# A change to a kernel

A Trainium2 kernel in Tile for eight cores. Each change is traced through the code before it is run; then its result is given, and at the end why.

## The inputs

From the reference program:

~~~python
kernel_name = 'mk_decoder_postln_d1_seqx_r4_7480cc'
~~~

The reference program's inputs, by name, type and shape, before any split over the cores:

~~~text
x: bfloat16 [16, 112, 512]
ctx_2048: bfloat16 [16, 375, 512]
L0_attn_gamma: bfloat16 [512]
L0_attn_beta: bfloat16 [512]
L0_attn_W1: bfloat16 [128, 512]
L0_attn_b1: bfloat16 [128]
L0_attn_W2: bfloat16 [64, 128]
L0_attn_b2: bfloat16 [64]
L0_attn_W3: bfloat16 [1, 64]
L0_attn_b3: bfloat16 [1]
L0_attn_Wqkv: bfloat16 [192, 512]
L0_attn_bqkv: bfloat16 [192]
L0_attn_Wout: bfloat16 [512, 64]
L0_attn_bout: bfloat16 [512]
L0_xattn_Wq: bfloat16 [512, 512]
L0_xattn_bq: bfloat16 [512]
L0_xattn_Wkv: bfloat16 [512, 1024]
L0_xattn_bkv: bfloat16 [1024]
L0_xattn_Wp: bfloat16 [512, 512]
L0_xattn_bp: bfloat16 [512]
L0_ffn_w1: bfloat16 [1408, 512]
L0_ffn_w2: bfloat16 [1408, 512]
L0_ffn_w3: bfloat16 [512, 1408]
~~~

## The kernel

This version passes the check below.

~~~python
import math
from itertools import chain
import concourse.bass as bass
import concourse.tile as tile
from concourse import mybir
from concourse.kernels.custom_comms.mesh import (
    tile_mesh_allgather_device,
    tile_mesh_alltoall_device,
)
A = mybir.AluOpType
F = mybir.ActivationFunctionType
X = mybir.AxisListType.X
XY = mybir.AxisListType.XY
BF = mybir.dt.bfloat16
F16 = mybir.dt.float16
F32 = mybir.dt.float32
RG = [list(range(8))]
ALL = ("core_a", "core_b", "hbm")
S = 112
D = 512
NK = 6000
KT = 125
NT = 48
NG = 12
KR = 36
NTOP = 11
QB = 128
HQ = 896
SENT = -3.0e38
E_SCALE = 32768.0
LN_E = math.log(E_SCALE)
def input_shard_spec():
    return {
        "x": (ALL, None, None),
        "ctx_2048": (ALL, None, None),
        "L0_ffn_w1": (ALL, None),
        "L0_ffn_w2": (ALL, None),
        "L0_ffn_w3": (None, ALL),
    }
def bf16_round(v):
    import numpy as np
    u = np.array([v], np.float32).view(np.uint32)
    u = ((u + 0x7FFF + ((u >> 16) & 1)) >> 16) << 16
    return float(u.astype(np.uint32).view(np.float32)[0])
def kernel(tc, ins, outs):
    from contextlib import ExitStack
    with ExitStack() as st:
        K(tc, ins, outs, st).run()
class K:
    def __init__(self, tc, ins, outs, st):
        self.tc, self.nc, self.ins, self.out = tc, tc.nc, ins, outs[0]
        pool = lambda name, bufs, **k: st.enter_context(tc.tile_pool(name=name, bufs=bufs, **k))
        ps = bass.MemoryType.PSUM
        self.c = pool("const", 1)
        self.w = pool("work", 2)
        self.sm = pool("small", 4)
        self.ep = pool("e16", 3)
        self.mx = pool("mx", 2, space=ps)
        self.ex = pool("ex", 3, space=ps)
        self.av = pool("av", 1, space=ps)
    def wide(self, name):
        return self.mx.tile([128, 2, 512], F32, name=name, tag="mx")
    def bank(self, name, dtype=F32):
        return self.ex.tile([128, 512 if dtype == F32 else 1024], dtype, name=name, tag="ex")
    def run(self):
        self.setup()
        self.loads()
        self.prep_l0()
        for _ in self.l0_front(0):
            pass
        self.prep_blocks()
        self.kv_front()
        for _ in self.l0_back(0):
            pass
        self.v_back()
        self.cross()
    def cross(self):
        lead, lag = 15, 2
        total = 14 * NG
        first = chain(self.ffn_weights(), self.l0_front(1), self.l0_back(1))
        second = None
        for s in range(-lead, total + lag):
            if 0 <= s < total:
                self.scores(s // NG, s % NG)
            a = s + lead
            if a < total:
                self.max_unit(a // NG, a % NG)
            v = s - lag
            if 0 <= v < total:
                self.attend(v // NG, v % NG)
                if v == 7 * NG - 1:
                    self.load_wp()
                    self.send_o(0)
                    second = self.tail(0)
            if s >= 0:
                next(first, None)
                if second is not None and s > 7 * NG + 12:
                    next(second, None)
        for rest in (first, second):
            for _ in rest:
                pass
        self.send_o(1)
        for _ in self.tail(1):
            pass
    def setup(self):
        nc, c = self.nc, self.c
        self.acc = self.av.tile([128, 4, 128], F32, name="acc")
        self.idf = c.tile([128, 128], F32, name="idf")
        nc.gpsimd.memset(self.idf[:], 1.0)
        nc.gpsimd.affine_select(
            out=self.idf[:], in_=self.idf[:], compare_op=A.is_equal, fill=0.0, base=0,
            pattern=[[-1, 128]], channel_multiplier=1,
        )
        self.idb = c.tile([128, 128], BF, name="idb")
        nc.vector.tensor_copy(self.idb[:], self.idf[:])
        self.nidb = c.tile([128, 128], BF, name="nidb")
        nc.vector.tensor_scalar(self.nidb[:], self.idf[:], -1.0, None, A.mult)
        self.offd = c.tile([128, 128], F32, name="offd")
        nc.vector.tensor_scalar(self.offd[:], self.idf[:], -1.0, 1.0, A.mult, A.add)
        self.onef = c.tile([128, 128], F32, name="onef")
        nc.vector.memset(self.onef[:], 1.0)
        self.oneb = c.tile([128, 128], BF, name="oneb")
        nc.vector.memset(self.oneb[:], 1.0)
        self.oneh = c.tile([128, 32], F16, name="oneh")
        nc.vector.memset(self.oneh[:], 1.0)
        self.mhalf = c.tile([128, 1], F32, name="mhalf")
        nc.vector.memset(self.mhalf[:], -0.5)
    def loads(self):
        nc, c, i = self.nc, self.c, self.ins
        self.x_sb = c.tile([S, 2, D], BF, name="x_sb")
        nc.sync.dma_start(self.x_sb[:], i["x"].rearrange("b s d -> s b d"))
        self.W1 = c.tile([128, D], BF, name="W1", tag="wm0")
        nc.sync.dma_start(self.W1[:], i["L0_attn_W1"][:, :])
        self.Wqkv = c.tile([128, 2, D], BF, name="Wqkv", tag="wm3")
        nc.sync.dma_start(self.Wqkv[:, 0], i["L0_attn_Wqkv"][0:128, :])
        nc.sync.dma_start(self.Wqkv[0:64, 1], i["L0_attn_Wqkv"][128:192, :])
        self.W2 = c.tile([64, 128], BF, name="W2")
        nc.sync.dma_start(self.W2[:], i["L0_attn_W2"][:, :])
        small = c.tile([128, 16], BF, name="small_b")
        nc.vector.memset(small[:], 0.0)
        col = lambda ap: ap.unsqueeze(1)
        nc.sync.dma_start(small[:, 0:4], i["L0_attn_gamma"].rearrange("(k p) -> p k", p=128))
        nc.sync.dma_start(small[:, 4:8], i["L0_attn_beta"].rearrange("(k p) -> p k", p=128))
        nc.sync.dma_start(small[:, 8:9], col(i["L0_attn_b1"][:]))
        nc.sync.dma_start(small[0:64, 9:10], col(i["L0_attn_b2"][:]))
        nc.sync.dma_start(small[64:128, 9:10], col(i["L0_attn_b2"][:]))
        nc.sync.dma_start(small[:, 12:13], i["L0_attn_b3"][:].unsqueeze(0).broadcast_to([128, 1]))
        nc.sync.dma_start(small[0:64, 13:14], i["L0_attn_W3"].rearrange("o g -> g o"))
        nc.sync.dma_start(small[64:128, 13:14], i["L0_attn_W3"].rearrange("o g -> g o"))
        self.smallf = c.tile([128, 16], F32, name="small_f")
        nc.vector.tensor_copy(self.smallf[:], small[:])
        self.small = small
        self.Wout = c.tile([128, 4, 64], BF, name="Wout")
        nc.sync.dma_start(self.Wout[:], i["L0_attn_Wout"].rearrange("(k p) c -> p k c", p=128))
        rows = c.tile([65, 1024], BF, name="rows")
        nc.sync.dma_start(rows[0:1, :], i["L0_xattn_bkv"][:].unsqueeze(0))
        nc.sync.dma_start(rows[32:33, 0:512], i["L0_xattn_bq"][:].unsqueeze(0))
        nc.sync.dma_start(rows[32:33, 512:1024], i["L0_xattn_bp"][:].unsqueeze(0))
        nc.sync.dma_start(rows[64:65, 0:512], i["L0_attn_bout"][:].unsqueeze(0))
        nc.sync.dma_start(rows[64:65, 512:704], i["L0_attn_bqkv"][:].unsqueeze(0))
        self.brow = {
            "bk": (0, rows[0:1, 0:512]), "bv": (0, rows[0:1, 512:1024]),
            "bq": (32, rows[32:33, 0:512]), "bp": (32, rows[32:33, 512:1024]),
            "bout": (64, rows[64:65, 0:512]), "bqkv": (64, rows[64:65, 512:704]),
        }
        big = c.tile([128, 8192], BF, name="big", tag="s16")
        self.cx = big[:KT, 0:3072].rearrange("p (t d) -> p t d", t=6)
        ctxr = i["ctx_2048"].rearrange("b s d -> (b s) d").rearrange("(t p) d -> p t d", p=KT)
        nc.sync.dma_start(self.cx[:, 0:3], ctxr[:, 0:3])
        nc.scalar.dma_start(self.cx[:, 3:6], ctxr[:, 3:6])
        self.Wkv = big[:, 3072:7168].rearrange("p (k c) -> p k c", k=4)
        wkv = i["L0_xattn_Wkv"].rearrange("(k p) c -> p k c", p=128)
        nc.scalar.dma_start(self.Wkv[:, :, 0:512], wkv[:, :, 0:512])
        nc.scalar.dma_start(self.Wkv[:, :, 512:1024], wkv[:, :, 512:1024])
        self.Wq = c.tile([128, 4, 512], BF, name="Wq")
        nc.sync.dma_start(self.Wq[:], i["L0_xattn_Wq"].rearrange("(k p) c -> p k c", p=128))
        self.w12 = c.tile([88, 2, 2, D], BF, name="w12", tag="w12")
        nc.sync.dma_start(self.w12[:, 0], i["L0_ffn_w1"].rearrange("(t p) d -> p t d", p=88))
        nc.sync.dma_start(self.w12[:, 1], i["L0_ffn_w2"].rearrange("(t p) d -> p t d", p=88))
        self.w3 = c.tile([128, 4, 176], BF, name="w3")
        nc.sync.dma_start(self.w3[:], i["L0_ffn_w3"].rearrange("(k p) h -> p k h", p=128))
    def bias(self, out, name, rows):
        p, row = self.brow[name]
        self.nc.tensor.matmul(out, self.oneb[p:p + 1, :rows], row, start=False, stop=True)
    def transpose4(self, dst, src, rows, cols=128, n=4, eng=None):
        nc = self.nc
        p = self.bank("tp", BF)
        pv = p[:].rearrange("p (n r) -> p n r", r=1024 // n)
        for k in range(n):
            nc.tensor.transpose(pv[:cols, k, :rows], src(k), self.idb[:rows, :rows])
        (eng or nc.scalar.copy)(dst, pv[:cols, :, :rows])
    def prep_l0(self):
        nc, c = self.nc, self.c
        self.W1T = c.tile([128, 4, 128], BF, name="W1T")
        self.transpose4(self.W1T[:], lambda k: self.W1[:, k * 128:(k + 1) * 128], 128)
        self.WqkvT = c.tile([128, 4, 192], BF, name="WqkvT")
        self.transpose4(self.WqkvT[:, :, 0:128], lambda k: self.Wqkv[:, 0, k * 128:(k + 1) * 128], 128)
        self.transpose4(self.WqkvT[:, :, 128:192], lambda k: self.Wqkv[0:64, 1, k * 128:(k + 1) * 128], 64)
        self.W2T = c.tile([128, 64], BF, name="W2T")
        self.transpose4(self.W2T[:].unsqueeze(1), lambda k: self.W2[:], 64, n=1)
        self.WoutT = c.tile([64, 4, 128], BF, name="WoutT")
        self.transpose4(self.WoutT[:], lambda k: self.Wout[:, k, :], 128, cols=64)
        self.Z = c.tile([128, 2], BF, name="Z")
        nc.vector.memset(self.Z[:], 0.0)
        nc.vector.tensor_copy(self.Z[0:64, 0:1], self.small[0:64, 13:14])
        nc.vector.tensor_copy(self.Z[64:128, 1:2], self.small[64:128, 13:14])
        self.iota = c.tile([S, S], F32, name="iota")
        nc.gpsimd.iota(self.iota[:], pattern=[[1, S]], base=0, channel_multiplier=0, allow_small_or_imprecise_dtypes=True)
        self.iotab = c.tile([S, S], BF, name="iotab")
        nc.vector.tensor_copy(self.iotab[:], self.iota[:])
    def prep_blocks(self):
        nc, c = self.nc, self.c
        chi = bf16_round(LN_E)
        clo = bf16_round(LN_E - chi)
        self.mt = []
        for k in range(2):
            m = c.tile([128, 2, 64], BF, name=f"mt{k}")
            nc.gpsimd.memset(m[:], 0.0)
            nc.gpsimd.memset(m[:, :, 34:35], chi)
            nc.gpsimd.memset(m[:, :, 35:36], clo)
            self.mt.append(m)
        self.kTB = c.tile([128, NK], BF, name="kTB")
        self.kTA = c.tile([128, NK], BF, name="kTA")
        for o in (32, 96):
            nc.gpsimd.memset(self.kTB[o:o + 4, :], 1.0)
        self.qT = [c.tile([128, HQ], BF, name=f"qT{h}") for h in range(2)]
        self.oS = [c.tile([64, HQ], BF, name=f"oS{h}") for h in range(2)]
        self.er = {}
        self.x1f = [c.tile([S, D], F32, name=f"x1f{h}") for h in range(2)]
    def ln_stats(self, y, eps=1e-5):
        nc = self.nc
        stt = self.sm.tile([S, 6], F32, name="ln_st")
        mv = self.sm.tile([S, 2], F32, name="ln_mv")
        nc.vector.bn_stats(stt[:], y)
        nc.vector.bn_aggr(mv[:], stt[:])
        ve = self.sm.tile([S, 1], F32, name="ln_ve")
        rs = self.sm.tile([S, 1], F32, name="ln_rs")
        nc.gpsimd.tensor_scalar(ve[:], mv[:, 1:2], eps, 1.0, A.add, A.mult)
        nc.gpsimd.tensor_tensor(rs[:], ve[:], self.mhalf[:S], A.pow)
        return mv[:, 0:1], rs[:]
    def ln_apply(self, out, y, ms):
        self.nc.vector.tensor_scalar(out, y, ms[0], ms[1], A.subtract, A.mult)
    def l0_front(self, h):
        nc, w = self.nc, self.w
        x = self.x_sb[:, h, :]
        ms = self.ln_stats(x)
        xh = w.tile([S, D], BF, name="xh", tag="t16", bufs=4)
        self.ln_apply(xh[:], x, ms)
        p = self.bank("xTp", BF)
        pv = p[:].rearrange("p (n r) -> p n r", r=256)
        for k in range(4):
            nc.tensor.transpose(pv[:, k, :S], xh[:, k * 128:(k + 1) * 128], self.idb[:S, :S])
        xnT = w.tile([128, 4, S], BF, name="xnT")
        for k in range(4):
            nc.vector.tensor_scalar(xnT[:, k], pv[:, k, :S], self.smallf[:, k:k + 1],
                                    self.smallf[:, 4 + k:5 + k], A.mult, A.add)
        hp = self.bank("hp")
        for k in range(4):
            nc.tensor.matmul(hp[:S, 0:128], xnT[:, k], self.W1T[:, k], start=k == 0, stop=k == 3)
        hrow = w.tile([S, 128], BF, name="hrow")
        nc.scalar.copy(hrow[:], hp[:S, 0:128])
        hq = self.bank("hq")
        for k in range(4):
            nc.tensor.matmul(hq[:, 0:S], self.W1T[:, k], xnT[:, k], start=k == 0, stop=k == 3)
        nhT = w.tile([128, S], BF, name="nhT")
        aT = w.tile([128, S], F32, name="aT")
        nc.vector.tensor_scalar(nhT[:], hq[:, 0:S], -1.0, None, A.mult)
        nc.vector.tensor_scalar(aT[:], hq[:, 0:S], self.smallf[:, 8:9], None, A.add)
        vp = self.bank("vp")
        for k in range(4):
            nc.tensor.matmul(vp[:S, 0:192], xnT[:, k], self.WqkvT[:, k], start=k == 0, stop=False)
        self.bias(vp[:S, 0:192], "bqkv", S)
        q0 = w.tile([S, 64], F32, name="q0")
        nc.vector.tensor_scalar(q0[:], vp[:S, 0:64], 1.0 / math.sqrt(2.0), None, A.mult)
        kv0 = w.tile([S, 128], BF, name="kv0")
        nc.scalar.copy(kv0[:], vp[:S, 64:192])
        yield
        simT = w.tile([S, S], F32, name="simT", bufs=1)
        for g in range(14):
            pr = w.tile([128, 2, 448], BF, name="pr", tag="pr", bufs=3)
            dp = self.bank("dp")
            i0 = 8 * g
            nc.tensor.matmul(dp[:, 0:448].rearrange("p (i j) -> p i j", j=S), hrow[:],
                             self.idb[:S, i0:i0 + 4].unsqueeze(2).broadcast_to([S, 4, S]), start=True, stop=False)
            nc.tensor.matmul(dp[:, 0:448].rearrange("p (i j) -> p i j", j=S), hrow[:],
                             self.nidb[:S, :S].unsqueeze(1).broadcast_to([S, 4, S]), start=False, stop=True)
            nc.scalar.activation(pr[:, 0], dp[:, 0:448], F.Relu, bias=self.smallf[:, 8:9])
            for u in range(4):
                ii = i0 + 4 + u
                nc.vector.tensor_scalar(pr[:, 1, u * S:(u + 1) * S], nhT[:], aT[:, ii:ii + 1], 0.0, A.add, A.max)
            p2 = self.wide("p2")
            for cc in range(2):
                for half in range(2):
                    nc.tensor.matmul(p2[64 * half:64 * half + 64, 0, cc * 224:(cc + 1) * 224], self.W2T[:],
                                     pr[:, cc, half * 224:(half + 1) * 224], start=True, stop=True)
            r2 = w.tile([128, 448], BF, name="r2")
            p3 = self.bank("p3")
            if g % 2:
                nc.vector.tensor_scalar(r2[:], p2[:, 0, 0:448], self.smallf[:, 9:10], 0.0, A.add, A.max)
            else:
                nc.scalar.activation(r2[:], p2[:, 0, 0:448], F.Relu, bias=self.smallf[:, 9:10])
            for cc in range(2):
                for u in range(2):
                    i = 4 * cc + u
                    nc.tensor.matmul(p3[:S, i:i + 3:2], r2[:, (2 * cc + u) * S:(2 * cc + u + 1) * S], self.Z[:],
                                     start=True, stop=True)
            (nc.vector.tensor_copy if g % 2 else nc.scalar.copy)(simT[:, i0:i0 + 8], p3[:S, 0:8])
            yield
        sim = self.bank("sim")
        nc.tensor.transpose(sim[:S, :S], simT[:], self.idf[:S, :S])
        s1 = w.tile([S, S], F32, name="s1", bufs=1)
        nc.vector.scalar_tensor_tensor(s1[:], sim[:S, :S], self.smallf[:S, 12:13], self.offd[:S, :S], A.add, A.mult)
        s2 = w.tile([S, S], F32, name="s2", bufs=1)
        m8 = self.sm.tile([S, 2, 8], F32, name="m8")
        ix = self.sm.tile([S, 2, 8], mybir.dt.uint32, name="ix")
        ixf = self.sm.tile([S, 2, 8], F32, name="ixf")
        nc.vector.max(m8[:, 0], s1[:])
        nc.vector.max_index(ix[:, 0], m8[:, 0], s1[:])
        nc.vector.match_replace(s2[:], m8[:, 0], s1[:], SENT)
        nc.vector.max(m8[:, 1], s2[:])
        nc.vector.max_index(ix[:, 1], m8[:, 1], s2[:])
        nc.vector.tensor_copy(ixf[:], ix[:])
        yield
        tr = self.wide("selT")
        trb = tr[:].rearrange("p a b -> p (a b)").bitcast(BF)
        for r in range(NTOP):
            oh = w.tile([S, S], BF, name="oh", bufs=3)
            nc.vector.tensor_scalar(oh[:], self.iotab[:], ixf[:, r // 8, r % 8:r % 8 + 1], None, A.is_equal)
            nc.tensor.transpose(trb[:S, r * 128:r * 128 + S], oh[:], self.idb[:S, :S])
        selT = w.tile([S, NTOP, S], BF, name="selT", bufs=1)
        trv = trb[:S, 0:NTOP * 128].rearrange("p (r i) -> p r i", i=128)[:, :, :S]
        nc.vector.tensor_copy(selT[:, 0:5], trv[:, 0:5])
        nc.scalar.copy(selT[:, 5:NTOP], trv[:, 5:NTOP])
        yield
        gk = self.wide("gk")
        gkf = gk[:].rearrange("p a b -> p (a b)")
        for r in range(NTOP):
            nc.tensor.matmul(gkf[:S, r * 64:r * 64 + 64], selT[:, r], kv0[:, 0:64], start=True, stop=True)
        pq = w.tile([S, NTOP, 64], F32, name="pq", bufs=1)
        nc.vector.tensor_tensor(pq[:], gkf[:S, 0:NTOP * 64].rearrange("p (r c) -> p r c", c=64),
                                q0[:].unsqueeze(1).broadcast_to([S, NTOP, 64]), A.mult)
        gv = self.wide("gv")
        gvf = gv[:].rearrange("p a b -> p (a b)")
        for r in range(NTOP):
            nc.tensor.matmul(gvf[:S, r * 64:r * 64 + 64], selT[:, r], kv0[:, 64:128], start=True, stop=True)
        sc = w.tile([S, NTOP, 32], F32, name="sc0", bufs=1)
        pqv = pq[:].rearrange("p r (h d) -> p r h d", d=2)
        nc.vector.tensor_tensor(sc[:], pqv[:, :, :, 0], pqv[:, :, :, 1], A.add)
        yield
        nm = self.sm.tile([S, 32], F32, name="nm32")
        nc.vector.tensor_reduce(nm[:], sc[:].rearrange("p r h -> p h r"), X, A.max)
        nc.vector.tensor_tensor(sc[:], sc[:], nm[:].unsqueeze(1).broadcast_to([S, NTOP, 32]), A.subtract)
        e0 = w.tile([S, NTOP, 32], F32, name="e0", bufs=1)
        nc.scalar.activation(e0[:], sc[:], F.Exp)
        yield
        sm = self.sm.tile([S, 32], F32, name="sm32")
        nc.vector.tensor_reduce(sm[:], e0[:].rearrange("p r h -> p h r"), X, A.add)
        nc.vector.tensor_tensor(pqv, gvf[:S, 0:NTOP * 64].rearrange("p (r h d) -> p r h d", d=2, h=32),
                                e0[:].unsqueeze(3).broadcast_to([S, NTOP, 32, 2]), A.mult)
        o0 = w.tile([S, 32, 2], F32, name="o0", bufs=1)
        nc.vector.tensor_reduce(o0[:].rearrange("p h d -> p (h d)"), pq[:].rearrange("p r c -> p c r"), X, A.add)
        rc = self.sm.tile([S, 32], F32, name="rc32")
        nc.vector.reciprocal(rc[:], sm[:])
        self.ao = w.tile([S, 32, 2], BF, name="ao")
        nc.vector.tensor_tensor(self.ao[:], o0[:], rc[:].unsqueeze(2).broadcast_to([S, 32, 2]), A.mult)
        yield
    def l0_back(self, h):
        nc, w = self.nc, self.w
        tp = self.bank("aoTp", BF)
        nc.tensor.transpose(tp[:64, :S], self.ao[:].rearrange("p h d -> p (h d)"), self.idb[:S, :S])
        aoT = w.tile([64, S], BF, name="aoT")
        nc.scalar.copy(aoT[:], tp[:64, :S])
        op = self.bank("op")
        nc.tensor.matmul(op[:S], aoT[:], self.WoutT[:].rearrange("p a b -> p (a b)"), start=True, stop=False)
        self.bias(op[:S], "bout", S)
        y = w.tile([S, D], F32, name="y", tag="t32", bufs=6)
        nc.vector.scalar_tensor_tensor(y[:], self.x_sb[:, h], 2.0, op[:S], A.mult, A.add)
        ms = self.ln_stats(y[:])
        x1b = w.tile([S, D], BF, name="x1b", tag="t16", bufs=4)
        self.ln_apply(x1b[:], y[:], ms)
        self.ln_apply(self.x1f[h][:], y[:], ms)
        yield
        x1T = w.tile([128, 4, S], BF, name="x1T")
        self.transpose4(x1T[:], lambda k: x1b[:, k * 128:(k + 1) * 128], S)
        qp = self.bank("qp")
        for k in range(4):
            nc.tensor.matmul(qp[:S], x1T[:, k], self.Wq[:, k], start=k == 0, stop=False)
        self.bias(qp[:S], "bq", S)
        qd = w.tile([S, 16, 2, 32], BF, name="qd", tag="t32", bufs=6)
        scale = 1.0 / math.sqrt(32.0)
        am = self.sm.tile([S, 16], F32, name="q_am")
        qv = qp[:S].rearrange("p (h d) -> p h d", d=32)
        nc.vector.tensor_reduce(am[:], qv, X, A.max, apply_absolute_value=True)
        sc = self.sm.tile([S, 16], F32, name="q_sc")
        nc.vector.tensor_scalar(sc[:], am[:], scale / 127.0, 1e-8, A.mult, A.max)
        iv = self.sm.tile([S, 16], F32, name="q_iv")
        nc.vector.reciprocal(iv[:], sc[:])
        nc.vector.tensor_scalar(iv[:], iv[:], scale, None, A.mult)
        t1 = w.tile([S, 16, 32], F32, name="q_t1", tag="t32", bufs=6)
        nc.vector.tensor_tensor(t1[:], qv, iv[:].unsqueeze(2).broadcast_to([S, 16, 32]), A.mult)
        t2 = w.tile([S, 16, 32], BF, name="q_t2", tag="t16", bufs=4)
        nc.vector.tensor_scalar(t2[:], t1[:], 12582912.0, -12582912.0, A.add, A.add)
        nc.vector.tensor_tensor(qd[:], t2[:].unsqueeze(2).broadcast_to([S, 16, 2, 32]),
                                sc[:].unsqueeze(2).unsqueeze(3).broadcast_to([S, 16, 2, 32]), A.mult)
        yield
        tq = self.bank("qTp", BF)
        qdf = qd[:].rearrange("p h u d -> p (h u d)")
        for s in range(8):
            nc.tensor.transpose(tq[:, s * S:(s + 1) * S], qdf[:, s * 128:(s + 1) * 128], self.idb[:S, :S])
        qs = w.tile([128, 8, S], BF, name="qs", tag="t32", bufs=6)
        nc.scalar.copy(qs[:], tq[:, 0:HQ].rearrange("p (s i) -> p s i", i=S))
        tile_mesh_alltoall_device(self.tc, self.qT[h][:].rearrange("p (r i) -> p r i", i=S), qs[:], replica_groups=RG)
        yield
    def kv_front(self):
        nc, c, w = self.nc, self.c, self.w
        kS = c.tile([64, 8, 6 * KT], BF, name="kS", tag="s12a")
        vS = c.tile([KT, 8, 6, 64], BF, name="vS", tag="s6")
        for t in range(6):
            cT = w.tile([128, 4, KT], BF, name="cT")
            self.transpose4(cT[:], lambda k: self.cx[:, t, k * 128:(k + 1) * 128], KT)
            kp = self.bank("kp")
            for k in range(4):
                nc.tensor.matmul(kp[:KT], cT[:, k], self.Wkv[:, k, 0:512], start=k == 0, stop=False)
            self.bias(kp[:KT], "bk", KT)
            vp = self.bank("vvp")
            for k in range(4):
                nc.tensor.matmul(vp[:KT], cT[:, k], self.Wkv[:, k, 512:1024], start=k == 0, stop=False)
            self.bias(vp[:KT], "bv", KT)
            nc.scalar.copy(vS[:, :, t, :], vp[:KT].rearrange("p (s c) -> p s c", c=64))
            am = self.sm.tile([KT, 16], F32, name="k_am")
            kv = kp[:KT].rearrange("p (h d) -> p h d", d=32)
            nc.vector.tensor_reduce(am[:], kv, X, A.max, apply_absolute_value=True)
            sc = self.sm.tile([KT, 16], F32, name="k_sc")
            nc.vector.tensor_scalar(sc[:], am[:], 1.0 / 127.0, 1e-8, A.mult, A.max)
            iv = self.sm.tile([KT, 16], F32, name="k_iv")
            nc.vector.reciprocal(iv[:], sc[:])
            t1 = w.tile([KT, 16, 32], F32, name="k_t1", tag="t32", bufs=6)
            nc.vector.tensor_tensor(t1[:], kv, iv[:].unsqueeze(2).broadcast_to([KT, 16, 32]), A.mult)
            t2 = w.tile([KT, 16, 32], F16, name="k_t2", tag="t16", bufs=4)
            nc.gpsimd.tensor_scalar(t2[:], t1[:], 1.0, 1536.0, A.mult, A.add)
            t3 = w.tile([KT, 16, 32], F16, name="k_t3", tag="t16", bufs=4)
            nc.gpsimd.tensor_scalar(t3[:], t2[:], -1536.0, 1.0, A.add, A.mult)
            t4 = w.tile([KT, 512], BF, name="k_t4", tag="t16", bufs=4)
            nc.gpsimd.tensor_tensor(t4[:].rearrange("p (h d) -> p h d", d=32), t3[:],
                                    sc[:].unsqueeze(2).broadcast_to([KT, 16, 32]), A.mult)
            self.transpose4(kS[:, :, t * KT:(t + 1) * KT], lambda s: t4[:, s * 64:(s + 1) * 64], KT, cols=64, n=8)
        kr = c.tile([64, 8, 6 * KT], BF, name="kr", tag="s12b")
        self.vr = c.tile([KT, 8, 6 * 64], BF, name="vr")
        tile_mesh_alltoall_device(self.tc, kr[:], kS[:], replica_groups=RG)
        tile_mesh_alltoall_device(self.tc, self.vr[:], vS[:].rearrange("p s t c -> p s (t c)"), replica_groups=RG)
        krf = kr[:].rearrange("p r n -> p (r n)")
        for a in range(2):
            src = krf[32 * a:32 * a + 32]
            nc.sync.dma_start(self.kTA[64 * a:64 * a + 32, :], src)
            nc.scalar.dma_start(self.kTA[64 * a + 32:64 * a + 64, :], src)
            nc.sync.dma_start(self.kTB[64 * a:64 * a + 32, :], src)
    def v_back(self):
        nc, c, w = self.nc, self.c, self.w
        v = self.vr[:].rearrange("p r (t c) -> p (r t) c", c=64)
        am = w.tile([KT, 64], F32, name="v_am")
        nc.vector.tensor_reduce(am[:], v.rearrange("p t c -> p c t"), X, A.max, apply_absolute_value=True)
        tp = self.bank("v_tp")
        nc.tensor.transpose(tp[:64, :KT], am[:], self.idf[:KT, :KT])
        self.sv = c.tile([128, 1], F32, name="sv")
        nc.vector.memset(self.sv[:], 1.0)
        nc.vector.tensor_reduce(self.sv[:64], tp[:64, :KT], X, A.max)
        nc.vector.tensor_scalar(self.sv[:64], self.sv[:64], 1.0 / 127.0, 1e-8, A.mult, A.max)
        iv = self.sm.tile([64, 1], F32, name="v_iv")
        nc.vector.reciprocal(iv[:], self.sv[:64])
        dg = w.tile([64, 64], F32, name="v_dg")
        nc.vector.tensor_scalar(dg[:], self.idf[:64, :64], iv[:], None, A.mult)
        bp = self.bank("v_bp")
        nc.tensor.matmul(bp[:KT, 0:64], self.onef[:64, :KT], dg[:], start=True, stop=True)
        ib = w.tile([KT, 64], F32, name="v_ib")
        nc.vector.tensor_copy(ib[:], bp[:KT, 0:64])
        self.vq = c.tile([KT, NT, 64], F16, name="vq")
        for q in range(6):
            sl = slice(q * 8, (q + 1) * 8)
            t1 = w.tile([KT, 8, 64], F32, name="v_t1", tag="t32", bufs=6)
            nc.gpsimd.tensor_tensor(t1[:], v[:, sl], ib[:].unsqueeze(1).broadcast_to([KT, 8, 64]), A.mult)
            t2 = w.tile([KT, 8, 64], F16, name="v_t2", tag="t16", bufs=4)
            nc.gpsimd.tensor_scalar(t2[:], t1[:], 1.0, 1536.0, A.mult, A.add)
            nc.gpsimd.tensor_scalar(self.vq[:, sl], t2[:], -1536.0, 1.0, A.add, A.mult)
        cp = self.bank("v_cp")
        for t in range(NT):
            nc.tensor.matmul(cp[:64, 0:1], self.vq[:, t], self.oneh[:KT, 0:1], start=t == 0, stop=t == NT - 1)
        self.nC = c.tile([128, 1], F32, name="nC")
        nc.vector.memset(self.nC[:], 0.0)
        nc.vector.tensor_scalar(self.nC[:64], cp[:64, 0:1], -1024.0, self.sv[:64], A.mult, A.mult)
    def ffn_weights(self):
        nc, c, w = self.nc, self.c, self.w
        part = c.tile([128, 3], F32, name="w_part")
        nc.vector.memset(part[:], 0.0)
        jk = w.tile([128, 1024], BF, name="w_jk", tag="t32", bufs=6)
        for j in range(2):
            nc.scalar.activation(jk[:88], self.w12[:, j].rearrange("p a b -> p (a b)"), F.Abs, accum_out=part[:88, j:j + 1])
        nc.scalar.activation(jk[:, 0:704], self.w3[:].rearrange("p a b -> p (a b)"), F.Abs, accum_out=part[:, 2:3])
        tp = self.bank("w_tp")
        nc.tensor.matmul(tp[:, 0:3], self.onef[:], part[:], start=True, stop=True)
        mine = c.tile([128, 3], F32, name="w_mine")
        nc.vector.tensor_copy(mine[:], tp[:, 0:3])
        yield
        every = c.tile([128, 8, 3], F32, name="w_every")
        tile_mesh_allgather_device(self.tc, every[:], mine[:], "R p f -> S p R f", replica_groups=RG)
        th = c.tile([128, 3], F32, name="w_th")
        nc.vector.tensor_reduce(th[:], every[:].rearrange("p r f -> p f r"), X, A.add)
        nc.vector.tensor_scalar(th[:], th[:], 0.5 / (1408 * 512), 0.5e-8, A.mult, A.add)
        nth = c.tile([128, 3], F32, name="w_nth")
        nc.vector.tensor_scalar(nth[:], th[:], -1.0, None, A.mult)
        yield
        def tern(dst, src, rows, j):
            lo = w.tile([128, 1024], BF, name="w_lo", tag="t32", bufs=6)
            n = 1024 if rows == 88 else 704
            nc.vector.tensor_scalar(lo[:rows, :n], src, nth[:rows, j:j + 1], None, A.is_lt)
            nc.vector.scalar_tensor_tensor(dst, src, th[:rows, j:j + 1], lo[:rows, :n], A.is_gt, A.subtract)
        self.wT = []
        for j in range(2):
            wq = w.tile([88, 2, D], BF, name="w_q", tag="t32", bufs=6)
            tern(wq[:].rearrange("p a b -> p (a b)"), self.w12[:, j].rearrange("p a b -> p (a b)"), 88, j)
            wm = c.tile([128, 4, 176], BF, name=f"w_m{j}", tag=f"wm{j}")
            for t in range(2):
                self.transpose4(wm[:, :, t * 88:(t + 1) * 88], lambda k: wq[:, t, k * 128:(k + 1) * 128], 88)
            wT = c.tile([128, 8, 704], BF, name=f"wT{j}", tag=("s12a", "s12b")[j])
            tile_mesh_allgather_device(self.tc, wT[:], wm[:].rearrange("p a b -> p (a b)"), "R p f -> S p R f", replica_groups=RG, stream="w")
            self.wT.append(wT)
            yield
        wq = w.tile([128, 4, 176], BF, name="w_q3", tag="t32", bufs=6)
        tern(wq[:].rearrange("p a b -> p (a b)"), self.w3[:].rearrange("p a b -> p (a b)"), 128, 2)
        wm = c.tile([88, 2, 512], BF, name="w_m3", tag="wm3")
        for t in range(2):
            self.transpose4(wm[:, t].rearrange("p (a b) -> p a b", a=4), lambda k: wq[:, k, t * 88:(t + 1) * 88], 128, cols=88)
        self.w3T = c.tile([88, 8, 1024], BF, name="w3T", tag="s16")
        tile_mesh_allgather_device(self.tc, self.w3T[:], wm[:].rearrange("p a b -> p (a b)"), "R p f -> S p R f", replica_groups=RG, stream="w")
        yield
    def max_unit(self, n, u):
        nc = self.nc
        qT, cols = self.qT[n // 7], slice(n % 7 * QB, (n % 7 + 1) * QB)
        if u == 0:
            self.nm6 = self.sm.tile([128, 2, 6], F32, name="nm6")
        a, j = u % 2, u // 2
        t = self.wide("sA")
        for r in range(2):
            p = 64 * a + 32 * r
            n0 = (2 * j + r) * 500
            nc.tensor.matmul(t[:, r, 0:500], qT[p:p + 32, cols], self.kTA[p:p + 32, n0:n0 + 500], start=True, stop=True)
        nc.vector.tensor_reduce(self.nm6[:, a, j:j + 1], t[:, :, 0:500], XY, A.max, negate=True)
        if u < NG - 1:
            return
        nm = self.sm.tile([128, 2], F32, name="nm")
        nc.vector.tensor_reduce(nm[:], self.nm6[:], X, A.min)
        mt = self.mt[n % 2]
        nc.vector.tensor_copy(mt[:, :, 32], nm[:])
        nc.vector.tensor_tensor(mt[:, :, 33], nm[:], mt[:, :, 32], A.subtract)
        tp = self.bank("mtp", BF)
        nc.tensor.transpose(tp[:, 0:128], mt[:].rearrange("p a b -> p (a b)"), self.idb[:])
        for o in (32, 96):
            nc.scalar.copy(self.qT[n // 7][o:o + 4, cols], tp[o:o + 4, 0:128])
    def scores(self, n, g):
        nc = self.nc
        qS, cols = self.qT[n // 7], slice(n % 7 * QB, (n % 7 + 1) * QB)
        e = self.ep.tile([KT, 2, 512], F16, name="e")
        ex = [self.bank("exA"), self.bank("exB")]
        for t in range(4):
            kt = 4 * g + t
            for a in range(2):
                nc.tensor.matmul(ex[a][:KT, t * 128:(t + 1) * 128], self.kTB[64 * a:64 * a + KR, kt * KT:(kt + 1) * KT],
                                 qS[64 * a:64 * a + KR, cols], start=True, stop=True)
        for a in range(2):
            nc.scalar.activation(e[:, a], ex[a][:KT], F.Exp)
        r = self.ep.tile([KT, 2, 512], F16, name="r")
        nc.gpsimd.tensor_scalar(r[:], e[:], 255.0 / E_SCALE, 1024.0, A.mult, A.add)
        self.er[n * NG + g] = (e, r)
    def attend(self, n, g):
        nc = self.nc
        e, r = self.er.pop(n * NG + g)
        if g == 0:
            self.avp = self.acc[:, n % 2]
        av = self.avp
        for t in range(4):
            kt = 4 * g + t
            ts = slice(t * 128, (t + 1) * 128)
            fl = dict(start=kt == 0, stop=kt == NT - 1)
            nc.tensor.matmul(av[64:96], self.oneh[:KT], e[:, 0, ts], **fl)
            nc.tensor.matmul(av[96:128], self.oneh[:KT], e[:, 1, ts], **fl)
            nc.tensor.matmul(av[0:32], self.vq[:, kt, 0:32], r[:, 0, ts], **fl)
            nc.tensor.matmul(av[32:64], self.vq[:, kt, 32:64], r[:, 1, ts], **fl)
        if g == NG - 1:
            self.finish_block(n)
    def finish_block(self, n):
        nc, w, av = self.nc, self.w, self.avp
        cols = slice(n % 7 * QB, (n % 7 + 1) * QB)
        sb = w.tile([128, 128], F32, name="av_sb")
        nc.scalar.activation(sb[:], av, F.Identity, bias=self.nC[:], scale=self.sv[:])
        tp = self.bank("s_tp")
        nc.tensor.transpose(tp[:, 0:64], sb[64:128], self.idf[64:128, 64:128])
        rc = self.sm.tile([128, 2], F32, name="rc")
        nc.vector.reciprocal(rc[:], tp[:, 0:64:32])
        nc.vector.tensor_scalar(rc[:], rc[:], E_SCALE / 255.0, 1e-8, A.mult, A.max)
        rb = self.bank("rbp")
        rcx = w.tile([128, 2, 32], F32, name="rcx")
        nc.vector.tensor_copy(rcx[:], rc[:].unsqueeze(2).broadcast_to([128, 2, 32]))
        nc.tensor.matmul(rb[:64, 0:128], rcx[:].rearrange("p a b -> p (a b)"), self.idf[:], start=True, stop=True)
        nc.vector.tensor_tensor(self.oS[n // 7][:, cols], sb[:64], rb[:64, 0:128], A.mult)
    def load_wp(self):
        nc, c, i = self.nc, self.c, self.ins
        self.Wp = c.tile([64, 8, 512], BF, name="Wp", tag="wp")
        nc.sync.dma_start(self.Wp[:], i["L0_xattn_Wp"].rearrange("(r p) c -> p r c", p=64))
    def send_o(self, h):
        if h == 0:
            self.oR = self.c.tile([64, 2, 8, S], BF, name="oR", tag="w12")
        tile_mesh_alltoall_device(self.tc, self.oR[:, h], self.oS[h][:].rearrange("p (r i) -> p r i", i=S), replica_groups=RG)
    def tail(self, h):
        nc, w = self.nc, self.w
        pp = self.bank("pp")
        for r in range(8):
            nc.tensor.matmul(pp[:S], self.oR[:, h, r], self.Wp[:, r], start=r == 0, stop=False)
        self.bias(pp[:S], "bp", S)
        y = w.tile([S, D], F32, name="y", tag="t32", bufs=6)
        nc.vector.tensor_tensor(y[:], self.x1f[h][:], pp[:S], A.add)
        ms = self.ln_stats(y[:])
        x2b = w.tile([S, D], BF, name="x1b", tag="t16", bufs=4)
        self.ln_apply(x2b[:], y[:], ms)
        x2f = w.tile([S, D], F32, name="x2f", tag="t32", bufs=6)
        self.ln_apply(x2f[:], y[:], ms)
        yield
        x2T = w.tile([128, 4, S], BF, name="x1T")
        self.transpose4(x2T[:], lambda k: x2b[:, k * 128:(k + 1) * 128], S)
        hid = self.c.tile([88, 16, S], BF, name="hid", tag="s6")
        for g in range(4):
            p = [self.bank("f1"), self.bank("f2")]
            for t in range(4):
                n = 4 * g + t
                for j in range(2):
                    wv = self.wT[j][:].rearrange("p r (k h) -> p r k h", k=4)
                    for k in range(4):
                        nc.tensor.matmul(p[j][:88, t * S:(t + 1) * S], wv[:, n // 2, k, (n % 2) * 88:(n % 2) * 88 + 88],
                                         x2T[:, k], start=k == 0, stop=k == 3)
            th = w.tile([88, 448], F32, name="th", tag="t32", bufs=6)
            nc.scalar.activation(th[:], p[0][:88, 0:448], F.Tanh, scale=0.5)
            nc.vector.scalar_tensor_tensor(hid[:, 4 * g:4 * g + 4].rearrange("p a b -> p (a b)"), th[:], 1.0,
                                           p[1][:88, 0:448], A.add, A.mult)
            yield
        fp = self.bank("fp")
        for n in range(16):
            nc.tensor.matmul(fp[:S], hid[:, n], self.w3T[:, n // 2, (n % 2) * 512:(n % 2) * 512 + 512], start=n == 0, stop=n == 15)
        yield
        y3 = w.tile([S, D], F32, name="y", tag="t32", bufs=6)
        nc.vector.scalar_tensor_tensor(y3[:], fp[:S], 0.5, x2f[:], A.mult, A.add)
        ms = self.ln_stats(y3[:])
        x3 = w.tile([S, D], BF, name="x3", tag="t16", bufs=4)
        self.ln_apply(x3[:], y3[:], ms)
        yield
        xa = self.c.tile([S, 8, D], BF, name=f"xa{h}", tag="s8")
        tile_mesh_allgather_device(self.tc, xa[:], x3[:], "R p c -> S p R c", replica_groups=RG)
        ov = self.out.rearrange("(r two) i d -> two i r d", two=2)
        nc.sync.dma_start(ov[h, :, 0:4], xa[:, 0:4])
        nc.scalar.dma_start(ov[h, :, 4:8], xa[:, 4:8])
        yield
~~~

## The check

Each version is built for the chip and then run in the instruction-level simulator with its race detector on. The run must end, and the outputs must be finite and agree with the reference within bounds. A version can fail by a data race, a semaphore race, a deadlock, NaN or inf, wrong values, a read of memory that it has not written, or a refusal by the build. The simulator fills memory that was never written with NaN and refuses most reads of bytes that still belong to an earlier tile. Tile gives a tile its slot at its first write; tiles of one tag take their slots in the order in which the code first writes them, while other ready work may be reordered; a deadlock over slots is found when the kernel is built. The race detector takes semaphore waits and drains, with what follows from them, as order. Queue order serves between TensorE's matmuls and transposes, except in the row-tile case below; on another engine it does not order a compute instruction's write after an earlier compute instruction's read, whatever the distance. It also counts as data races, when nothing orders them, two engines on one PSUM bank and 32-partition quadrant, reads included; two matmuls from different row tiles of one tiling mode into one bank and quadrant; and two Pool instructions in which different Q7 cores both read or both write the same 16 partitions, the cores being counted from each operand's start partition. A wait on an engine's compute instruction covers its earlier compute instructions. Most reads of SBUF or PSUM bytes last written under another tensor's name are refused, padding included.

## Change 1, to the kernel above

~~~diff
--- before.py
+++ after.py
@@ -1,5 +1,4 @@
 import math
-from itertools import chain
 import concourse.bass as bass
 import concourse.tile as tile
 from concourse import mybir
@@ -63,45 +62,44 @@
     def bank(self, name, dtype=F32):
         return self.ex.tile([128, 512 if dtype == F32 else 1024], dtype, name=name, tag="ex")
     def run(self):
+        drain = lambda gen: [None for _ in gen]
         self.setup()
         self.loads()
         self.prep_l0()
-        for _ in self.l0_front(0):
-            pass
+        drain(self.l0_front(0))
         self.prep_blocks()
         self.kv_front()
-        for _ in self.l0_back(0):
-            pass
+        drain(self.l0_back(0))
         self.v_back()
-        self.cross()
+        drain(self.l0_front(1))
+        drain(self.l0_back(1))
+        drain(self.ffn_weights())
+        self.load_wp()
+        E = mybir.EngineType
+        with self.tc.manual_schedule(engines={E.PE, E.Activation, E.DVE, E.Pool}):
+            self.cross()
+        self.send_o(1)
+        drain(self.tail(0))
+        drain(self.tail(1))
+    def at(self, step, fn):
+        self.todo.setdefault(step, []).append(fn)
     def cross(self):
-        lead, lag = 15, 2
+        lead, lag = NG + 6, 2
         total = 14 * NG
-        first = chain(self.ffn_weights(), self.l0_front(1), self.l0_back(1))
-        second = None
-        for s in range(-lead, total + lag):
+        self.todo = {}
+        for s in range(-lead, total + lag + 8):
+            for fn in self.todo.pop(s, []):
+                fn()
             if 0 <= s < total:
                 self.scores(s // NG, s % NG)
             a = s + lead
             if a < total:
-                self.max_unit(a // NG, a % NG)
+                self.max_unit(a // NG, a % NG, s)
             v = s - lag
             if 0 <= v < total:
-                self.attend(v // NG, v % NG)
-                if v == 7 * NG - 1:
-                    self.load_wp()
-                    self.send_o(0)
-                    second = self.tail(0)
-            if s >= 0:
-                next(first, None)
-                if second is not None and s > 7 * NG + 12:
-                    next(second, None)
-        for rest in (first, second):
-            for _ in rest:
-                pass
-        self.send_o(1)
-        for _ in self.tail(1):
-            pass
+                self.attend(v // NG, v % NG, s)
+            if s == 7 * NG + lag + 8:
+                self.send_o(0)
     def setup(self):
         nc, c = self.nc, self.c
         self.acc = self.av.tile([128, 4, 128], F32, name="acc")
@@ -238,6 +236,21 @@
         nc.gpsimd.tensor_scalar(ve[:], mv[:, 1:2], eps, 1.0, A.add, A.mult)
         nc.gpsimd.tensor_tensor(rs[:], ve[:], self.mhalf[:S], A.pow)
         return mv[:, 0:1], rs[:]
+    def ln_hops(self, y, eps=1e-5):
+        nc = self.nc
+        stt = self.sm.tile([S, 6], F32, name="ln_st")
+        mv = self.sm.tile([S, 2], F32, name="ln_mv")
+        ve = self.sm.tile([S, 1], F32, name="ln_ve")
+        rs = self.sm.tile([S, 1], F32, name="ln_rs")
+        nc.vector.bn_stats(stt[:], y)
+        yield
+        nc.vector.bn_aggr(mv[:], stt[:])
+        yield
+        nc.gpsimd.tensor_scalar(ve[:], mv[:, 1:2], eps, 1.0, A.add, A.mult)
+        yield
+        nc.gpsimd.tensor_tensor(rs[:], ve[:], self.mhalf[:S], A.pow)
+        yield
+        return mv[:, 0:1], rs[:]
     def ln_apply(self, out, y, ms):
         self.nc.vector.tensor_scalar(out, y, ms[0], ms[1], A.subtract, A.mult)
     def l0_front(self, h):
@@ -532,7 +545,7 @@
         self.w3T = c.tile([88, 8, 1024], BF, name="w3T", tag="s16")
         tile_mesh_allgather_device(self.tc, self.w3T[:], wm[:].rearrange("p a b -> p (a b)"), "R p f -> S p R f", replica_groups=RG, stream="w")
         yield
-    def max_unit(self, n, u):
+    def max_unit(self, n, u, s):
         nc = self.nc
         qT, cols = self.qT[n // 7], slice(n % 7 * QB, (n % 7 + 1) * QB)
         if u == 0:
@@ -546,15 +559,19 @@
         nc.vector.tensor_reduce(self.nm6[:, a, j:j + 1], t[:, :, 0:500], XY, A.max, negate=True)
         if u < NG - 1:
             return
+        nm6, mt = self.nm6, self.mt[n % 2]
         nm = self.sm.tile([128, 2], F32, name="nm")
-        nc.vector.tensor_reduce(nm[:], self.nm6[:], X, A.min)
-        mt = self.mt[n % 2]
-        nc.vector.tensor_copy(mt[:, :, 32], nm[:])
-        nc.vector.tensor_tensor(mt[:, :, 33], nm[:], mt[:, :, 32], A.subtract)
-        tp = self.bank("mtp", BF)
-        nc.tensor.transpose(tp[:, 0:128], mt[:].rearrange("p a b -> p (a b)"), self.idb[:])
-        for o in (32, 96):
-            nc.scalar.copy(self.qT[n // 7][o:o + 4, cols], tp[o:o + 4, 0:128])
+        box = {}
+        def transpose():
+            box["tp"] = self.bank("mtp", BF)
+            nc.tensor.transpose(box["tp"][:, 0:128], mt[:].rearrange("p a b -> p (a b)"), self.idb[:])
+        def copy(o):
+            nc.scalar.copy(qT[o:o + 4, cols], box["tp"][o:o + 4, 0:128])
+        self.at(s + 1, lambda: nc.vector.tensor_reduce(nm[:], nm6[:], X, A.min))
+        self.at(s + 2, lambda: nc.vector.tensor_copy(mt[:, :, 32], nm[:]))
+        self.at(s + 3, lambda: nc.vector.tensor_tensor(mt[:, :, 33], nm[:], mt[:, :, 32], A.subtract))
+        self.at(s + 4, transpose)
+        self.at(s + 5, lambda: (copy(32), copy(96)))
     def scores(self, n, g):
         nc = self.nc
         qS, cols = self.qT[n // 7], slice(n % 7 * QB, (n % 7 + 1) * QB)
@@ -570,7 +587,7 @@
         r = self.ep.tile([KT, 2, 512], F16, name="r")
         nc.gpsimd.tensor_scalar(r[:], e[:], 255.0 / E_SCALE, 1024.0, A.mult, A.add)
         self.er[n * NG + g] = (e, r)
-    def attend(self, n, g):
+    def attend(self, n, g, s):
         nc = self.nc
         e, r = self.er.pop(n * NG + g)
         if g == 0:
@@ -585,22 +602,27 @@
             nc.tensor.matmul(av[0:32], self.vq[:, kt, 0:32], r[:, 0, ts], **fl)
             nc.tensor.matmul(av[32:64], self.vq[:, kt, 32:64], r[:, 1, ts], **fl)
         if g == NG - 1:
-            self.finish_block(n)
-    def finish_block(self, n):
+            self.finish_block(n, s)
+    def finish_block(self, n, s):
         nc, w, av = self.nc, self.w, self.avp
         cols = slice(n % 7 * QB, (n % 7 + 1) * QB)
         sb = w.tile([128, 128], F32, name="av_sb")
-        nc.scalar.activation(sb[:], av, F.Identity, bias=self.nC[:], scale=self.sv[:])
-        tp = self.bank("s_tp")
-        nc.tensor.transpose(tp[:, 0:64], sb[64:128], self.idf[64:128, 64:128])
         rc = self.sm.tile([128, 2], F32, name="rc")
-        nc.vector.reciprocal(rc[:], tp[:, 0:64:32])
-        nc.vector.tensor_scalar(rc[:], rc[:], E_SCALE / 255.0, 1e-8, A.mult, A.max)
-        rb = self.bank("rbp")
         rcx = w.tile([128, 2, 32], F32, name="rcx")
-        nc.vector.tensor_copy(rcx[:], rc[:].unsqueeze(2).broadcast_to([128, 2, 32]))
-        nc.tensor.matmul(rb[:64, 0:128], rcx[:].rearrange("p a b -> p (a b)"), self.idf[:], start=True, stop=True)
-        nc.vector.tensor_tensor(self.oS[n // 7][:, cols], sb[:64], rb[:64, 0:128], A.mult)
+        box = {}
+        def transpose():
+            box["tp"] = self.bank("s_tp")
+            nc.tensor.transpose(box["tp"][:, 0:64], sb[64:128], self.idf[64:128, 64:128])
+        def spread():
+            box["rb"] = self.bank("rbp")
+            nc.tensor.matmul(box["rb"][:64, 0:128], rcx[:].rearrange("p a b -> p (a b)"), self.idf[:], start=True, stop=True)
+        self.at(s + 1, lambda: nc.scalar.activation(sb[:], av, F.Identity, bias=self.nC[:], scale=self.sv[:]))
+        self.at(s + 2, transpose)
+        self.at(s + 3, lambda: nc.vector.reciprocal(rc[:], box["tp"][:, 0:64:32]))
+        self.at(s + 4, lambda: nc.vector.tensor_scalar(rc[:], rc[:], E_SCALE / 255.0, 1e-8, A.mult, A.max))
+        self.at(s + 5, lambda: nc.gpsimd.tensor_copy(rcx[:], rc[:].unsqueeze(2).broadcast_to([128, 2, 32])))
+        self.at(s + 6, spread)
+        self.at(s + 7, lambda: nc.vector.tensor_tensor(self.oS[n // 7][:, cols], sb[:64], box["rb"][:64, 0:128], A.mult))
     def load_wp(self):
         nc, c, i = self.nc, self.c, self.ins
         self.Wp = c.tile([64, 8, 512], BF, name="Wp", tag="wp")
@@ -614,39 +636,53 @@
         pp = self.bank("pp")
         for r in range(8):
             nc.tensor.matmul(pp[:S], self.oR[:, h, r], self.Wp[:, r], start=r == 0, stop=False)
+            if r % 3 == 2:
+                yield
         self.bias(pp[:S], "bp", S)
+        yield
         y = w.tile([S, D], F32, name="y", tag="t32", bufs=6)
         nc.vector.tensor_tensor(y[:], self.x1f[h][:], pp[:S], A.add)
-        ms = self.ln_stats(y[:])
+        yield
+        ms = yield from self.ln_hops(y[:])
         x2b = w.tile([S, D], BF, name="x1b", tag="t16", bufs=4)
         self.ln_apply(x2b[:], y[:], ms)
+        yield
         x2f = w.tile([S, D], F32, name="x2f", tag="t32", bufs=6)
         self.ln_apply(x2f[:], y[:], ms)
-        yield
         x2T = w.tile([128, 4, S], BF, name="x1T")
-        self.transpose4(x2T[:], lambda k: x2b[:, k * 128:(k + 1) * 128], S)
+        tp = self.bank("tp", BF)
+        pv = tp[:].rearrange("p (n r) -> p n r", n=4)
+        for k in range(4):
+            nc.tensor.transpose(pv[:, k, :S], x2b[:, k * 128:(k + 1) * 128], self.idb[:S, :S])
+        yield
+        nc.scalar.copy(x2T[:], pv[:, :, :S])
+        yield
         hid = self.c.tile([88, 16, S], BF, name="hid", tag="s6")
-        for g in range(4):
-            p = [self.bank("f1"), self.bank("f2")]
-            for t in range(4):
-                n = 4 * g + t
+        for g in range(8):
+            p = self.bank("f12")
+            pv = p[:, 0:448].rearrange("p (j t i) -> p j t i", j=2, t=2)
+            for t in range(2):
                 for j in range(2):
                     wv = self.wT[j][:].rearrange("p r (k h) -> p r k h", k=4)
                     for k in range(4):
-                        nc.tensor.matmul(p[j][:88, t * S:(t + 1) * S], wv[:, n // 2, k, (n % 2) * 88:(n % 2) * 88 + 88],
-                                         x2T[:, k], start=k == 0, stop=k == 3)
-            th = w.tile([88, 448], F32, name="th", tag="t32", bufs=6)
-            nc.scalar.activation(th[:], p[0][:88, 0:448], F.Tanh, scale=0.5)
-            nc.vector.scalar_tensor_tensor(hid[:, 4 * g:4 * g + 4].rearrange("p a b -> p (a b)"), th[:], 1.0,
-                                           p[1][:88, 0:448], A.add, A.mult)
+                        nc.tensor.matmul(pv[:88, j, t], wv[:, g, k, t * 88:t * 88 + 88], x2T[:, k], start=k == 0, stop=k == 3)
+                yield
+            th = w.tile([88, 224], F32, name="th", tag="t32", bufs=6)
+            nc.scalar.activation(th[:], p[:88, 0:224], F.Tanh, scale=0.5)
             yield
+            nc.vector.scalar_tensor_tensor(hid[:, 2 * g:2 * g + 2].rearrange("p a b -> p (a b)"), th[:], 1.0,
+                                           p[:88, 224:448], A.add, A.mult)
+        yield
         fp = self.bank("fp")
         for n in range(16):
             nc.tensor.matmul(fp[:S], hid[:, n], self.w3T[:, n // 2, (n % 2) * 512:(n % 2) * 512 + 512], start=n == 0, stop=n == 15)
+            if n % 3 == 2:
+                yield
         yield
         y3 = w.tile([S, D], F32, name="y", tag="t32", bufs=6)
         nc.vector.scalar_tensor_tensor(y3[:], fp[:S], 0.5, x2f[:], A.mult, A.add)
-        ms = self.ln_stats(y3[:])
+        yield
+        ms = yield from self.ln_hops(y3[:])
         x3 = w.tile([S, D], BF, name="x3", tag="t16", bufs=4)
         self.ln_apply(x3[:], y3[:], ms)
         yield
~~~

### Trace

1. Hunks in order.
 - Import: `chain` goes.
 - `run`: `l0_front(1)`, `l0_back(1)`, `ffn_weights` and `load_wp` move before `cross`. `cross` sits in `manual_schedule` over PE, Activation, DVE, Pool. Both tails follow `send_o(1)`.
 - `cross`: lead 15 becomes 18, and a `todo` table is run at the top of each step.
 - `ln_hops`: a generator form of `ln_stats`.
 - `max_unit`: the nm/mt/transpose/copy chain is deferred to s+1..s+5 (tags nm6, nm, ex; rows 32-35 and 96-99 of qT).
 - `attend`/`finish_block`: the chain is deferred to s+1..s+7 (acc bank, av_sb, rc, rcx, ex), and the rcx copy moves from DVE to Pool.
 - `tail`: more yields, an inlined transpose, and eight groups in one bank `f12` instead of four in `f1`/`f2` (tags ex, t32, s6).

2. Moved work: are shared `const` tags still free in order? `wT0` takes s12a (kS) and `wT1` takes s12b (kr); kS is last read by the alltoall in `kv_front` and kr by the kTA/kTB DMAs there. `w_m0` takes wm0 (W1, read in `prep_l0`), `w_m3` takes wm3 (Wqkv, likewise), and w3T takes s16 (cx and Wkv, read in `kv_front`). oR takes w12, last read by `tern` in the drained `ffn_weights`. `hid` takes s6 after vS. Each earlier tenant's readers stand earlier in the code. `self.ao` for h=1 is written by `l0_front(1)` just before `l0_back(1)` reads it. No tag grows, so there is no space question.

3. Does a score read qT before its maxima are in place? Block n ends its maxima at a=12n+11, that is s=12n-7. The chain runs at 12n-6 (nm), 12n-5, 12n-4, 12n-3 (transpose) and 12n-2 (copies). `scores(n,0)` runs at s=12n. For n=0: -7, copies at -2, scores at 0. For n=7: s=77, copies at 82, scores at 84. For n=13: s=149, copies at 154, scores at 156. The copies overwrite rows 32-35, which `max_unit` with r=1 reads, but the block's last such read is at 12n-7. Settled by the arithmetic.

4. Could a deferred closure see another block's data? `nm6, mt = self.nm6, self.mt[n % 2]` binds locally; `self.nm6` is replaced at u==0 on step 12n-6, after todo has already run the reduce in that step. `box`, `nm`, `qT`, `cols` and `n` are locals of each call. In `finish_block`, `av = self.avp` is bound before the next g==0 rebinding. The two parities of mt are 12 steps apart, while a chain lasts five. No late binding.

5. Slots of `ex` (3 banks) under a fixed order: can a request wait for a later instruction? Modulo 12, the maxima end at s≡5, so mtp is written at 9 and read at 10. Attention ends at s≡1: the activation is at 2, s_tp is written at 3 and read at 4, rbp is written at 7 and read at 8. The three never overlap. At step 9, mtp plus exA and exB make three. At step 10 todo issues the copies before the new `scores`, so the release precedes the next request. Steps 3-4 and 7-8 go the same way. Thus every wait points to an earlier instruction.

6. Other slots. `e` and `r` have 3 buffers: at step s, e(s), e(s-1) and e(s-2) live, and e(s-3) was last read by `attend` at step s-1. mx has 2 slots, one tile per step with its reduce in the same step. av_sb lives from s+1 to s+7 with two buffers and twelve steps between blocks. No cycle.

7. The acc bank: may PE start block n+1 while ACT reads block n? The last `attend` of n is at s; at s+1 todo issues the ACT read first, then `attend(n+1,0)` writes the other column half of the same bank. The Trainium skill (PSUM) says two engines on one bank and quadrant collide; acc is one tensor and Tile serialises same-bank pairs of two engines within a tensor. The `start` flag clears bits over the bank, but block n's groups are complete by then.

8. The end of the loop: the last attend, v=167, is at s=169, its chain ends at 176, and the range runs to 177. `send_o(0)` fires at s=94; block 6 attends last at s=85 and writes oS at 92. Nothing is left in todo, and oS[0] is fully written before being sent.

9. Operands: `nc.gpsimd.tensor_copy(rcx, rc…)` reads SBUF and writes SBUF, so the skill's rule that GpSimd cannot touch PSUM is kept. All Pool operands nearby start at partition 0, so each core keeps its own partitions.

10. Row tiles: `max_unit` writes r=0 and r=1 to separate banks of a wide tile, and `scores` writes a=0 and a=1 to separate banks. Reuse of either waits on a DVE or ACT reader. No same-bank pair.

11. Tail indices: with n=2g+t, n//2=g and n%2=t, so `wv[:, g, k, t * 88:…]` is the old operand. `pv` is j*224+t*112, so columns 0:224 are w1 and 224:448 are w2, matching the `hid[:, 2 * g:2 * g + 2]` order. Groups inside the bank close one after another, so a later `start` clearing bits destroys no open sum. ACT and DVE reads of the bank belong to one tensor and are serialised.

12. Does t32 (6 buffers) lock up in `tail`? Live: y, x2f, then eight `th`, then y3. x2f stays until y3. A strict rotation would bring th5 to x2f's slot, and x2f's reader needs all of hid. Tile allocates slots from a free pool, however, and each th is freed by its `scalar_tensor_tensor`, so th5 finds a free slot. This rests on the free-pool rule; it is the tightest spot.

13. `ln_hops` returns its pair through `yield from`, and draining runs every part. The LN tiles are written before being read. Both tails come after `send_o(1)`, so oR halves 0 and 1 are written. hid and xa of tail 1 wait for tail 0's readers, which are earlier.

14. The interiors of `manual_schedule` and the mesh alltoall are not printed; nothing visible makes the call at s=94 illegal.

15. Weighing: no certain fault emerged. The riskiest new access is the bank sharing by deferred mtp/s_tp/rbp, closed by `for fn in self.todo.pop(s, [])` running ahead of `self.scores`. The residual doubts are the t32 allocation and the unprinted manual scheduling. The forecast is a pass.

Verdict before the run: it passes the check (chance of passing: 77 in 100).

### Result

The version passed the check.

## Why change 1 passed

A near version deadlocked:

~~~text
concourse.bass_interp.DeadlockException: Deadlock detected!
Tile exB_6347 (needed by I-6349, InstMatmult from kernel.py::588) is waiting for a slot of tag 'ex' of pool 'ex' (bufs=3); all of that tag's slots are held by exA_6346, f12_6334, s_tp_6343.
If the tiles on a line above must be live at the same time, raise bufs= for their tag or give some of them another tag.
Core 0, ins I-6350, InstMatmult from kernel.py::588 deadlocked waiting for instruction I-6349, InstMatmult from kernel.py::588 to start in instruction I-6350
Core 0, ins I-6351, InstMatmult from kernel.py::588 deadlocked waiting for instruction I-6350, InstMatmult from kernel.py::588 to start in instruction I-6351
[cut]
~~~

From that version to this one:

~~~diff
--- before.py
+++ after.py
@@ -80,4 +80,5 @@
             self.cross()
         self.send_o(1)
+        drain(self.tail(0))
         drain(self.tail(1))
     def at(self, step, fn):
@@ -87,5 +88,4 @@
         total = 14 * NG
         self.todo = {}
-        second = None
         for s in range(-lead, total + lag + 8):
             for fn in self.todo.pop(s, []):
@@ -101,9 +101,4 @@
             if s == 7 * NG + lag + 8:
                 self.send_o(0)
-                second = self.tail(0)
-            if second is not None and s > 7 * NG + lag + 24:
-                next(second, None)
-        for _ in second:
-            pass
     def setup(self):
         nc, c = self.nc, self.c
~~~

A tight place is tag `ex`: three banks, with the four compute engines held to the written order inside `manual_schedule` (its interior is not printed; the message shows each PE matmul waiting for the one before it). Each step of `cross` that calls `scores` takes `exA` and `exB`, leaving one bank for `mtp`, `s_tp` or `rbp`. Modulo 12 these are taken at steps 9, 3 and 7 and read at 10, 4 and 8, where `for fn in self.todo.pop(s, [])` runs before `self.scores`. So three banks suffice as long as nothing else holds one.

`drain(self.tail(0))` after the loop keeps it so. The near version advanced `tail(0)` inside the loop. Its message has `f12`, `s_tp` and `exA` holding all three banks while `exB` waits. The ids fit eight `f12` matmuls before `s_tp`, and the code agrees: the generator's twelfth advance, at s = 122, stops at the first yield in the first `f12` group, and `s_tp` is taken at s = 123, with the remaining `f12` matmuls and the reads that free the bank still to be written. Those matmuls queue on PE behind the `exB` one. The reciprocal that frees `s_tp` stands on DVE behind this step's maxima reduce, whose matmuls also queue behind `exB`. The rule, a slot waiting on instructions behind its waiter, comes from the message and the code.

The trace in hindsight. The forecast was right. Step 5 decided it: `mtp`, `s_tp` and `rbp` never overlap, and with `exA` and `exB` make three banks; its recount holds. It did not spell out that an `f12` from a tail would be a fourth, though step 1 has both tails after `send_o(1)`.

Step 7 is false in "the other column half of the same bank": `acc` is [128, 4, 128], so each block takes 128 of 512 columns, a quarter; its ordering argument stands. The step numbers in steps 3 and 8 recount correctly.

Step 12 calls `t32` the tightest spot; by the recount `ex` is tighter, since all three of its banks are taken at steps 3, 7 and 9. Step 12 rested on the free-pool allocation and step 14 on unprinted interiors of `manual_schedule` and the alltoall. The pass settles both for this check, as it does the bank sharing; the chip was not run.

To carry over. When a loop's engine order is fixed and a generator is advanced inside it, count per step every PSUM bank of the tag that is live, those held across a yield included. Check that each slot's releasing read does not stand behind the instruction that waits for the slot.
